# A change to a kernel

A Trainium2 kernel in raw Bass. Each change is traced through the code before it is run; then its result is given, and at the end why.

## The inputs

From the reference program:

~~~python
kernel_name = 'mk_vit_tower_cls_d1_tok_img512_r4_966690'
~~~

The reference program's inputs, by name, type and shape:

~~~text
x: float32 [8, 3, 224, 224]
cls_tok: float32 [1, 1, 128]
L0_tok_W: float32 [128, 48]
L0_tok_b: float32 [128]
L0_tok_cls: float32 [1, 1, 128]
L0_attn_Wqkv: float32 [384, 128]
L0_attn_bqkv: float32 [384]
L0_attn_Wproj: float32 [128, 128]
L0_attn_bproj: float32 [128]
L0_ffn_Wg: float32 [128, 16]
L0_ffn_bg: float32 [16]
L0_ffn_We: float32 [16, 128, 128]
L0_ffn_be: float32 [16, 128]
~~~

## The kernel

This version passes the check below. Parts that the changes do not touch are left out, as marked.

~~~python
from contextlib import ExitStack
from itertools import chain, zip_longest
import concourse.bass as bass
from concourse import mybir
F32 = mybir.dt.float32
BF16 = mybir.dt.bfloat16
U32 = mybir.dt.uint32
F32R = mybir.dt.float32r
ALU = mybir.AluOpType
ACT = mybir.ActivationFunctionType
AX = mybir.AxisListType
ds = bass.ds
B = 8
IMG, PATCH = 224, 4
GRID = IMG // PATCH
NP_ = GRID * GRID
N = NP_ + 2
C = 128
FEAT = 3 * PATCH * PATCH
HEADS, HD = 8, 16
GH = B * HEADS
EXPERTS = 16
P = 128
NT = -(-N // P)
LAST = N - P * (NT - 1)
GROUPS = [(g, min(4, NT - 4 * g)) for g in range(-(-NT // 4))]
NG = len(GROUPS)
EPS = 1e-5
SCALE = HD ** -0.5
THETA = 10000.0
CW = 448
NC = N // CW
CHUNKS = [(c * CW, CW if c < NC - 1 else N - CW * (NC - 1)) for c in range(NC)]
CMAX = CHUNKS[-1][1]
HALF = 1570
STRIPS = 2 * NT
BW = 504
UW = 2 * BW
UPH = -(-STRIPS * HALF // UW)
SLOTS = 3
RING = 6
# ... lines 42 to 51 left out
def strips_begun(columns):
    return min(STRIPS, -(-columns // HALF))
# ... lines 54 to 57 left out
A_KINDS = ["embed", "rows", "value", "query", "key"]
A_PIECES = [(kind, i) for kind in A_KINDS for i in range(1 if kind == "rows" else NG)]
NA = len(A_PIECES)
# ... lines 61 to 64 left out
def lay(*runs):
    at = {}
# ... lines 67 to 79 left out
assert sum(len(at) for at in A_AT.values()) == sum(parts_of(*piece) for piece in A_PIECES)
assert sum(len(at) for at in C_AT.values()) == sum(parts_of(*piece) for piece in C_PIECES)
# ... lines 82 to 100 left out
PARTS_ = 2
Q_PARTS = [0, 0, 1]
K_PARTS = [0, 1, 0]
ROWS_AT = [0, HD, 2 * HD + 2]
SHIFT_AT = 2 * HD
SHIFT_ROWS = 2
KS = 3 * HD + SHIFT_ROWS
TILE = 64
NQ = 2 * HALF
NSH = NT * P
LOADS = 2 * (2 * 3 + 1)
# ... lines 112 to 114 left out
QSPAN = [(0, 2), (2, 4), (4, 6), (6, NC)]
# ... lines 116 to 118 left out
SAFE = 60.0
def wait_apart(engine, sem, count, passed):
    engine.wait_ge(sem, count)
    engine.sem_inc(passed, 1)
def rows_of(t):
    return LAST if t == NT - 1 else P
def vit_tower(nc, io, out):
    def dram(name, shape, dt=F32):
        return nc.dram_tensor(name, shape, dt, kind="Internal").ap()
    qk_s = dram("qk_scratch", (B, 2, PARTS_, C, N))
    h_s = dram("h_scratch", (B, P, NT, C))
    v_s = dram("v_scratch", (B, P, HEADS, NT, HD))
    o_s = dram("o_scratch", (GH, P, OW))
    shift_s = dram("shift_scratch", (GH, SHIFT_ROWS, NSH))
# ... lines 133 to 135 left out
    def following(b, k=1):
        if isinstance(b, int):
            return b + k
        return nc.s_assert_within(b + k, k, B - 1, skip_runtime_bounds_check_because="the If around it sees to it")
    def previous(b):
        return nc.s_assert_within(b - 1, 0, B - 2, skip_runtime_bounds_check_because="the If around it sees to it")
    ctx = ExitStack()
    with ctx:
        def sb(name, shape, dt=F32):
            return ctx.enter_context(nc.sbuf_tensor(name, shape, dt))
        def sem(name):
            return ctx.enter_context(nc.semaphore(name))
        WE = sb("WE", [TILE + FK, C])
        WQK = sb("WQK", [C, 2, C])
        BQK = sb("BQK", [C, 4])
        WV = sb("WV", [C, C])
        BV = sb("BV", [P, C])
        COS = sb("COS", [C, N])
        SIN = sb("SIN", [C, N])
# ... lines 155 to 160 left out
        HSUM = sb("HSUM", [C, HEADS])
        ss = sb("ss", [C, 2])
        nrm = sb("nrm", [C, 2])
        ab = sb("ab", [C, 2])
        bound = sb("bound", [C, 4])
        hq = sb("hq", [1, 3 * HEADS])
        flag = sb("flag", [1, 1], U32)
        DX = sb("DX", [C, N])
        XS, DEN, SUMS = DX[0:3 + FEAT, :], DX, DX[64:64 + 4 * HEADS, 0:OW]
        H = sb("H", [P, NT, C])
        XN = sb("XN", [P, NT, C])
        WROW, sq = XN[:, 0:2, :], XN[:, 2, :]
        NUM = XN[:, :, :].rearrange("p t c -> p (t c)")[:, 0:N]
        XNT = sb("XNT", [C, SPAN])
        XR = XNT[0:FK, :]
        XS2, XR2 = DX[TILE:TILE + FK, :], XNT[TILE:TILE + FK, :]
        VRES = sb("VRES", [P, NT * C])
        V = VRES[:, :].rearrange("p (h t d) -> p h t d", h=HEADS, d=HD)
        H1 = VRES[:, :].rearrange("p (t c) -> p t c", c=C)
        PARTS = sb("PARTS", [C, PARTS_, N])
        QM, KM = PARTS[0:KR, 0, :], PARTS[0:KR, 1, :]
# ... lines 182 to 185 left out
        QB = sb("QB", [C, CMAX])
        QSH = sb("QSH", [C, CMAX])
# ... lines 188 to 191 left out
        NHL = sb("NHL", [P, SHIFT_ROWS, NT])
# ... lines 193 to 207 left out
        KA = [sb(f"KA{i}", [P, N]) for i in range(2)]
        QA = [sb(f"QA{i}", [P, NQ]) for i in range(2)]
        VH = [sb(f"VH{i}", [P, NT, HD]) for i in range(2)]
        VX = [sb(f"VX{i}", [P, NT, 2 * HD]) for i in range(2)]
        E = sb("E", [P, EW])
        OB = sb("OB", [P, JW])
        S = [ctx.enter_context(nc.psum_tensor(f"S{i}", [P, 2, 512], F32)) for i in range(SLOTS)]
        PO = [ctx.enter_context(nc.psum_tensor(f"PO{i}", [P, 512], F32)) for i in range(2)]
        RT = QB[TILE:TILE + NT, 0:P]
        RT_ROWS = QB[TILE:TILE + FK, 0:P]
        WX = [WS[TILE:TILE + FK, :], gb[TILE:TILE + FK, :]]
# ... lines 219 to 227 stand in the diff
        weights_in = sem("weights_in")
        consts = sem("consts")
        rows_set = sem("rows_set")
        zeros_ready = sem("zeros_ready")
        shift_zeroed = sem("shift_zeroed")
        bound_step = sem("bound_step")
        exp_loaded = sem("exp_loaded")
        passed = sem("passed")
        pixels_in = sem("pixels_in")
        a_issued = sem("a_issued")
        a_drained = sem("a_drained")
        a_chain = sem("a_chain")
        folded = sem("folded")
        rstd_ready = sem("rstd_ready")
# ... lines 242 to 247 stand in the diff
        xs_copied = sem("xs_copied")
        side_ready = sem("side_ready")
        side_turned = sem("side_turned")
        parts_ready = sem("parts_ready")
        h_stored = sem("h_stored")
        v_stored = sem("v_stored")
        qk_stored = sem("qk_stored")
# ... lines 255 to 261 left out
        qk_in = [sem(f"qk_in{i}") for i in range(2)]
        v_in = [sem(f"v_in{i}") for i in range(2)]
# ... lines 264 to 288 left out
        def _(sp):
            for s, v in ((scores, 1), (used, 2 * STRIPS), (v_staged, 1), (o_out[0], 1), (o_out[1], 1),
# ... lines 291 to 296 left out
                sp.sem_inc(s, v)
# ... lines 298 to 301 left out
            for dst, src, arrived in ((WE[0:FK, :], io["w_embed"], embed_in), (ident[:], io["ident"], embed_in),
                             (WROW, io["w_row"], early_in),
                             (BQK[:, 0:2], io["b_qk"], early_in), (BQK[0:C:2, 2:4], io["b_qk"][1:C:2, :], early_in),
                             (BQK[1:C:2, 2:4], io["b_qk"][0:C:2, :], early_in), (HSUM[:], io["head_sum"], early_in),
# ... lines 306 to 312 left out
                sp.dma_start(dst, src).then_inc(arrived, 16)
            sp.wait_ge(zeros_ready, 1)
            sp.dma_start(shift_s.rearrange("g r n -> (g r n)").rearrange("(p f) -> p f", p=P),
                         VRES[:, 0:GH * SHIFT_ROWS * NSH // P]).then_inc(shift_zeroed, 16)
# ... lines 317 to 319 left out
            def store_h(a, g=None, u=0):
                wait_apart(sp, a_drained, NA * a + NG, passed)
                for i, (t0, t1) in enumerate(QUARTERS):
                    paced(g, u + PACE * i)
                    sp.dma_start(h_s[a, :, t0:t1, :], H[:, t0:t1, :]).then_inc(h_stored, 16)
            def store_rows(a):
                wait_apart(sp, a_drained, NA * a + NG + 1, passed)
                sp.dma_start(rows_s[a].rearrange("(t p) -> t p", p=P), RT).then_inc(rows_stored, 16)
            def load_rows(a, g=None, u=0):
                paced(g, u)
                wait_apart(sp, rows_stored, 16 * a + 16, passed)
                sp.dma_start(XR[:, 0:N], rows_s[a, 0:N].partition_broadcast(FK)).then_inc(rows_in, 16)
            def store_v(a, g=None, u=0):
                wait_apart(sp, a_drained, NA * a + 2 * NG + 1, passed)
                for i in range(4):
                    paced(g, u + PACE * i)
                    sp.dma_start(v_s[a, :, 2 * i:2 * i + 2, :, :], V[:, 2 * i:2 * i + 2, :, :]).then_inc(v_stored, 16)
            def store_parts(a, side, g=None, u=0):
                for i, (c0, c1) in enumerate(QSPAN):
                    wait_apart(sp, parts_ready, 2 * NC * a + NC * side + c1, passed)
                    x, y = CHUNKS[c0][0], CHUNKS[c1 - 1][0] + CHUNKS[c1 - 1][1]
                    for p in range(PARTS_):
                        paced(g, u + PACE * (2 * i + p))
                        sp.dma_start(qk_s[a, side, p, :, x:y], PARTS[:, p, x:y]).then_inc(qk_stored, 16)
            def rows(a, head, side, p):
                return qk_s[a, side, p, ds(head * HD, HD), :]
            def find_maxima(a):
                sp.wait_ge(qk_stored, 256 * a + 256)
                sp.wait_ge(v_stored, 64 * a + 64)
                wait_apart(sp, shift_zeroed, 16, passed)
                with sp.Fori(0, HEADS) as head:
                    sp.wait_ge(m_reduced, MPI * a + NT * NMAX * head + 1)
                    for i in range(3):
                        sp.dma_start(QM[i * HD:(i + 1) * HD, :], rows(a, head, 0, Q_PARTS[i])).then_inc(m_loaded, 16)
                        sp.dma_start(KM[i * HD:(i + 1) * HD, :], rows(a, head, 1, K_PARTS[i])).then_inc(m_loaded, 16)
                    sp.wait_ge(m_split, HEADS * a + head + 1)
                    with nc.allow_non_contiguous_dma(reason="a column of maxima becomes a row"):
                        for r in range(SHIFT_ROWS):
                            sp.dma_start(shift_s[ds(HEADS * a + head, 1), r, :].rearrange("g (t p) -> p (g t)", p=P),
                                         NHL[:, r, :]).then_inc(m_stored, 16)
                wait_apart(sp, m_stored, 32 * HEADS * a + 32 * HEADS + 32, passed)
            def load_queries(a, head, par, g=None):
                comps = slice(head * HD, (head + 1) * HD)
                sp.dma_start(VH[par][:], v_s[a, :, head, :, :]).then_inc(v_in[par], 16)
                for n, base in enumerate((0, TILE)):
                    for i, at in enumerate(ROWS_AT):
                        paced(g, PACE * (3 * n + i))
                        sp.dma_start(QA[par][base + at:base + at + HD, 0:N],
                                     qk_s[a, 0, Q_PARTS[i], comps, :]).then_inc(qk_in[par], 16)
            def load_keys(a, head, par, g=None):
                comps = slice(head * HD, (head + 1) * HD)
                for n, base in enumerate((0, TILE)):
                    for i, at in enumerate(ROWS_AT):
                        paced(g, PACE * (6 + 3 * n + i))
                        sp.dma_start(KA[par][base + at:base + at + HD, :],
                                     qk_s[a, 1, K_PARTS[i], comps, :]).then_inc(qk_in[par], 16)
                    sp.dma_start(QA[par][base + SHIFT_AT:base + SHIFT_AT + SHIFT_ROWS, 0:N],
                                 shift_s[HEADS * a + head, :, 0:N]).then_inc(qk_in[par], 16)
# ... lines 378 to 389 left out
            def load_den(c, turn, g=None, u=0):
                wait_apart(sp, inverse_stored, 16 * turn + 16, passed)
                for half in range(2):
                    for j in range(4):
                        q = HALF * half + JW * j
                        w = min(J_WIDTHS[j], N - q)
                        paced(g, u + PACE * (4 * half + j))
                        sp.dma_start(DEN[:, q:q + w],
                                     r_s[c, :, j, JW * half:JW * half + w][:, None, :].to_broadcast([HEADS, HD, w])
                                     ).then_inc(den_in, 16)
            def load_residual(c, g=None, u=0):
                for i, (t0, t1) in enumerate(QUARTERS):
                    paced(g, u + PACE * i)
                    sp.dma_start(H[:, t0:t1, :], h_s[c, :, t0:t1, :]).then_inc(h_in, 16)
            def load_attention(c, g=None, u=0):
                for half in range(2):
                    for j in range(4):
                        q = HALF * half + JW * j
                        w = min(J_WIDTHS[j], N - q)
                        paced(g, u + PACE * (4 * half + j))
                        sp.dma_start(NUM[:, q:q + w],
# ... lines 411 to 416 left out
            def store_out(c, turn, g=None, u=0):
                wait_apart(sp, c_drained, NCP * turn + NCP, passed)
                for i, (t0, t1) in enumerate(QUARTERS):
                    t1 = min(t1, NT - 1)
                    paced(g, u + PACE * i)
                    sp.dma_start(out[c, P * t0:P * t1, :].rearrange("(t p) c -> p t c", p=P),
                                 H1[:, t0:t1, :]).then_inc(out_stored, 16)
                sp.dma_start(out[c, P * (NT - 1):N, :], H1[0:LAST, NT - 1, :]).then_inc(out_stored, 16)
            sp.sem_inc(rows_stored, 16)
            sp.sem_inc(rows_in, 16)
            sp.wait_ge(h_copied, NG)
# ... lines 428 to 447 stand in the diff
                    if h == MAXIMA_AT[0]:
                        with sp.If(b + (1 - needed) * B < B - 1):
                            find_maxima(following(b))
                    if h < HEADS - 1:
                        wait_apart(sp, scores, UPH * g + 1, passed)
                        wait_apart(sp, v_staged, g + 1, passed)
                        load_queries(b, h + 1, (h + 1) % 2, g)
                        if h == ROUTE_HEAD:
                            with sp.If(b > 0):
                                load_expert(b)
                        load_keys(b, h + 1, (h + 1) % 2, g)
                    else:
                        with sp.If(b < B - 1):
                            wait_apart(sp, scores, UPH * g + 1, passed)
                            wait_apart(sp, v_staged, g + 1, passed)
                            sp.wait_ge(qk_stored, 256 * b + 512)
                            sp.wait_ge(v_stored, 64 * b + 128)
                            load_queries(following(b), 0, 0, g)
                            load_keys(following(b), 0, 0, g)
                    if h == 1:
                        with sp.If(b < B - 1):
                            store_rows(following(b))
                        with sp.If(b > 0):
                            load_sums(previous(b), b, g, 28)
                        with sp.If(b < B - 1):
                            load_rows(following(b), g, 44)
                    if h == 2:
                        with sp.If(b < B - 1):
                            wait_apart(sp, xs_ready, NG + b + 1, passed)
                        with sp.If(b > 0):
                            store_inverse(previous(b), b)
                            load_den(previous(b), b, g, 28)
                    if h == 6:
                        with sp.If(b < B - 2):
# ... lines 482 to 486 left out
                    if h == 1:
                        with sp.If(b < B - 1):
                            store_h(following(b), g, 44)
                    if h == 2:
                        with sp.If(b < B - 1):
                            wait_apart(sp, h_stored, 64 * b + 128, passed)
                        with sp.If(b > 0):
                            load_residual(previous(b), g, 44)
                            load_attention(previous(b), g, 52)
                        with sp.If(b < B - 1):
                            store_v(following(b), g, 70)
                    if h in (3, 4):
                        with sp.If(b < B - 1):
                            store_parts(following(b), h - 3, g, 46)
                    if h == 7:
                        with sp.If(b > 0):
# ... lines 503 to 513 left out
        def _(pool):
            nc.gpsimd.memset(VRES[:], 0.0).then_inc(zeros_ready, 1)
            nc.gpsimd.memset(ones[:], 1.0).then_inc(consts, 1)
            for i in range(2):
                nc.gpsimd.memset(VX[i][:, :, HD:], 1.0).then_inc(consts, 1)
            for i in range(2):
                nc.gpsimd.memset(KA[i][:], 1.0).then_inc(rows_set, 1)
                nc.gpsimd.memset(QA[i][:, N:NQ], 0.0).then_inc(rows_set, 1)
            pool.wait_ge(weights_in, 6 * 16)
            for i in range(2 * NC):
                x, w = CHUNKS[i % NC]
                pool.wait_ge(side_ready, i + 1)
                nc.gpsimd.tensor_tensor(turned_side(i), turned_side(i), SIN[:, x:x + w], ALU.mult).then_inc(side_turned, 1)
            with pool.Fori(0, GH // 2) as pair:
                for par in range(2):
                    g = 2 * pair + par
                    wait_apart(pool, v_in[par], 16 * pair + 16, passed)
                    wait_apart(pool, used, STRIPS * g + STRIPS, passed)
                    nc.gpsimd.tensor_copy(VX[par][:, :, 0:HD], VH[par][:]).then_inc(v_staged, 1)
        @block.scalar
        def _(act):
            for g, (t, n) in enumerate(GROUPS):
                r = LAST if g == NG - 1 else P
                act.wait_ge(a_issued, g + 1)
                nc.scalar.activation(H[0:r, 4 * g:4 * g + n, :],
                                     EMBED_PS[g % 4][0:r, 0:n * C].rearrange("p (t c) -> p t c", c=C),
                                     ACT.Copy).then_inc(h_copied, 1)
            act.wait_ge(folded, 6)
            pairs = [ps.rearrange("p (c two) -> p two c", two=2) for ps in (FOLD_PS[:, C:2 * C], FOLD_PS[:, 2 * C:3 * C])]
            nc.scalar.activation(WV[0:FK, :], FOLD_PS[:, 0:C], ACT.Copy)
            nc.scalar.activation(WQK[0:FK, :, :], FOLD_PS[:, C:3 * C].rearrange("p (s c) -> p s c", c=C), ACT.Copy)
            for side in range(2):
                wx = WX[side].rearrange("p (c two) -> p two c", two=2)
                for i in range(2):
                    last = nc.scalar.activation(wx[:, i, :], pairs[side][:, 1 - i, :], ACT.Copy)
            last.then_inc(folded, 1)
            act.wait_ge(early_in, 8 * 16)
            nc.scalar.activation(sq, WROW[:, 0, :], ACT.Square, accum_out=ss[:, 0:1]).then_inc(bound_step, 1)
            act.wait_ge(bound_step, 1)
            nc.scalar.activation(sq, WROW[:, 1, :], ACT.Square, accum_out=ss[:, 1:2]).then_inc(bound_step, 1)
            nc.scalar.activation(ab[:], BQK[:, 0:2], ACT.Abs).then_inc(bound_step, 1)
            act.wait_ge(bound_step, 3)
            nc.scalar.activation(nrm[:], ss[:], ACT.Sqrt, scale=float(C)).then_inc(bound_step, 1)
            act.wait_ge(consts, 4)
            nc.scalar.activation(den[:], ones[0:1, 0:1], ACT.Exp).then_inc(exp_loaded, 1)
            for g in range(NG):
                x, y = 4 * g * P, min(N, 4 * g * P + 4 * P)
                act.wait_ge(xs_ready, g + 1)
                nc.scalar.activation(XR2[:, x:y], XR[:, x:y], ACT.Copy).then_inc(xs_copied, 1)
# ... lines 563 to 569 stand in the diff
            def exp_unit(g, u):
                act.wait_ge(scores, UPH * g + u + 2)
                if u % SLOTS == 2:
                    i = u // SLOTS - 1
                    done = strips_begun(SLOTS * UW * i) if i >= 0 else strips_begun(SLOTS * UW * (GPH - 1)) - STRIPS
                    act.wait_ge(used, STRIPS * g + done + 2 * STRIPS)
                at = u % RING * UW
                nc.scalar.activation(E[:, at:at + UW].rearrange("p (n w) -> p n w", w=BW),
                                     S[u % SLOTS][:, :, 0:BW], ACT.Exp, scale=SCALE).then_inc(probs, 1)
# ... lines 579 to 589 left out
        def _(dve):
            class Chain:
# ... lines 592 to 595 left out
                def link(self, ins, image, apart=False):
# ... lines 597 to 599 left out
                    if apart and not isinstance(count, int):
# ... lines 601 to 610 left out
            def aggregate(link, image):
# ... lines 612 to 616 left out
                link.link(nc.vector.tensor_scalar(v, v, EPS, None, ALU.add), image)
                link.link(nc.vector.tensor_scalar(NEWT[:].bitcast(U32), v.bitcast(U32), 1, None,
                                                   ALU.logical_shift_right), image)
                link.link(nc.vector.tensor_scalar(RSTD[:].bitcast(U32), NEWT[:].bitcast(U32), -1.0,
                                                   float(0x5f3759df), ALU.mult, ALU.add), image)
                for _ in range(4):
                    link.link(nc.vector.scalar_tensor_tensor(z, y, -0.5, y, ALU.mult, ALU.mult), image)
                    link.link(nc.vector.tensor_tensor(z, z, v, ALU.mult), image)
                    link.link(nc.vector.scalar_tensor_tensor(y, z, 1.5, y, ALU.add, ALU.mult), image)
            def normalise(src, g):
                for t in range(4 * g, 4 * g + GROUPS[g][1]):
                    r = rows_of(t)
                    last = nc.vector.tensor_scalar(XN[0:r, t, :], src[0:r, t, :], MV[0:r, t, 0:1],
                                                   RSTD[0:r, t:t + 1], ALU.subtract, ALU.mult)
# ... lines 631 to 634 left out
            def before_job(a, i, bank):
                kind, g = A_PIECES[i]
                later = not isinstance(a, int)
                if kind == "embed":
# ... lines 639 to 642 left out
                    dve.wait_ge(a_issued, NA * a + i + 1)
                    nc.vector.tensor_copy(H[0:r, 4 * g:4 * g + n, :], groups(bank, n)[0:r]).then_inc(a_drained, 1)
                    dve.wait_ge(a_drained, NA * a + i + 1)
                    last = statistics(H, g, n)
                    if g == NG - 1:
                        ac.link(last, a, apart=True)
                        aggregate(ac, a)
                        dve.sem_inc(rstd_ready, 1)
                elif kind == "rows":
                    dve.wait_ge(a_issued, NA * a + i + 1)
                    nc.vector.tensor_copy(RT, bank[0:NT, 0:P]).then_inc(a_drained, 1)
                elif kind == "value":
                    n = GROUPS[g][1]
                    r = LAST if g == NG - 1 else P
                    if g == 0 and not later:
                        dve.wait_ge(shift_zeroed, 16)
                    if g == 0 and later:
                        dve.wait_ge(out_stored, 80 * a)
                        dve.wait_ge(v_stored, 64 * a)
                    dve.wait_ge(a_issued, NA * a + i + 1)
                    bias = BV[0:r, :].rearrange("p (h d) -> p h d", d=HD)[:, None]
                    nc.vector.tensor_tensor(V[0:r, :, 4 * g:4 * g + n, :].rearrange("p h t d -> p t h d"),
                                            bank[0:r, 0:n * C].rearrange("p (t h d) -> p t h d", h=HEADS, d=HD),
                                            bias.to_broadcast([r, n, HEADS, HD]) if n > 1 else bias,
                                            ALU.add).then_inc(a_drained, 1)
                else:
                    side = A_KINDS.index(kind) - 3
# ... lines 670 to 672 left out
                    if g == 0 and (later or side == 1):
                        dve.wait_ge(qk_stored, 256 * a + 128 * side)
                    dve.wait_ge(a_issued, NA * a + i + 1)
                    nc.vector.tensor_scalar(QB[:, 0:w], bank[:, 0:w], BQK[:, side:side + 1], None,
                                            ALU.add).then_inc(a_drained, 1)
                    if later:
                        wait_apart(dve, a_drained, NA * a + i + 1, passed)
                    else:
                        dve.wait_ge(a_drained, NA * a + i + 1)
# ... lines 682 to 689 left out
                    last.then_inc(parts_ready, 1)
                    if g < NG - 1:
                        dve.wait_ge(parts_ready, 2 * NC * a + NC * side + g + 1)
            def scale_job(a, x, y):
                wait_apart(dve, rows_in, 16 * a + 16, passed)
                nc.vector.tensor_tensor(XR[:, x:y], XR[:, x:y], XS[:, x:y], ALU.mult).then_inc(xs_ready, 1)
            def turn_job(turn):
# ... lines 697 to 706 left out
                nc.vector.tensor_scalar(mean[:], mean[:], 1.0 / N, None, ALU.mult).then_inc(routed, 1)
            def turned(turn, g, bank):
# ... lines 709 to 716 left out
                if g == NG - 1:
                    cc.link(nc.vector.tensor_reduce(mean[:], part_sum[:], AX.X, ALU.add), turn)
                    nc.vector.tensor_scalar(mean[:], mean[:], 1.0 / N, None, ALU.mult).then_inc(routed, 1)
            def maxima_job(a):
                with dve.Fori(0, HEADS) as head:
                    n0 = MPI * a + NT * NMAX * head
                    wait_apart(dve, m_loaded, MLOADS * 16 * (HEADS * a + head + 1), passed)
                    def tile(t, r):
# ... lines 725 to 731 left out
                        nc.vector.tensor_reduce(MX[0:r, NT - 1:NT] if isinstance(t, int) else MX[0:r, ds(t, 1)],
                                                MXC[0:r, :], AX.X, ALU.max).then_inc(m_chain, 1)
# ... lines 734 to 738 left out
                    nc.vector.tensor_scalar(NM[:], MX[:], -1.0, None, ALU.mult).then_inc(m_chain, 1)
# ... lines 740 to 747 left out
            def attention_job(turn):
                dve.wait_ge(h_in, 16 * NQT * (turn + 1))
                cc.link(nc.vector.tensor_tensor(H[:], H[:], BP[:, None, :].to_broadcast([P, NT, C]), ALU.add), turn, apart=True)
                dve.wait_ge(num_in, OLOADS * 16 * (turn + 1))
                wait_apart(dve, den_in, OLOADS * 16 * (turn + 1), passed)
                nc.vector.tensor_tensor(NUM, NUM, DEN[:], ALU.mult).then_inc(attn_ready, 1)
            def after_job(turn, i, bank):
# ... lines 755 to 761 left out
                if kind == "project":
                    nc.vector.tensor_tensor(H1[0:r, 4 * g:4 * g + n, :], groups(bank, n)[0:r],
                                            H[0:r, 4 * g:4 * g + n, :], ALU.add).then_inc(c_drained, 1)
# ... lines 765 to 769 left out
                elif kind == "route":
                    nc.vector.tensor_tensor(logits[:], bank[0:1, 0:EXPERTS], BG[:], ALU.add).then_inc(c_drained, 1)
# ... lines 772 to 774 left out
                    nc.vector.tensor_scalar(negm[:], top[:, 0:1], -1.0, None, ALU.mult).then_inc(routed, 1)
                elif kind == "gate":
                    cc.link(nc.vector.tensor_copy(gcol[:], bank[:, 0:1]), turn)
                    nc.vector.tensor_scalar(gb[:], bank[:, 4:4 + C], gcol[:], None, ALU.mult).then_inc(c_drained, 1)
                    dve.wait_ge(c_drained, NCP * turn + i + 1)
                    nc.vector.tensor_tensor(H1[:, 0:NT - 1, :], H1[:, 0:NT - 1, :],
                                            gb[:, None, :].to_broadcast([P, NT - 1, C]), ALU.add)
                    cc.link(nc.vector.tensor_tensor(H1[0:LAST, NT - 1, :], H1[0:LAST, NT - 1, :], gb[0:LAST, :],
                                                    ALU.add), turn)
                else:
                    nc.vector.scalar_tensor_tensor(H1[0:r, 4 * g:4 * g + n, :], groups(bank, n)[0:r], gcol[0:r, :],
                                                   H1[0:r, 4 * g:4 * g + n, :], ALU.mult, ALU.add).then_inc(c_drained, 1)
# ... lines 787 to 795 left out
            nc.vector.memset(MV[:], 1.0).then_inc(consts, 1)
            dve.wait_ge(consts, 4)
            dve.wait_ge(embed_in, 32)
            nc.vector.tensor_copy(WE[TILE:TILE + FK, :], WE[0:FK, :])
            dve.wait_ge(pixels_in, 32)
            for half in range(2):
                x, y = NP_ // 2 * half, (NP_ // 2, N)[half]
                nc.vector.tensor_copy(XS2[:, x:y], XS[:, x:y]).then_inc(doubled, 1)
            nc.vector.tensor_reduce(wmean[:], WE[0:FK, :], AX.X, ALU.add).then_inc(folded, 1)
            dve.wait_ge(folded, 1)
            nc.vector.tensor_scalar(wmean[:], wmean[:], 1.0 / C, None, ALU.mult).then_inc(folded, 1)
            dve.wait_ge(folded, 2)
            nc.vector.tensor_scalar(WEC, WE[0:FK, :], wmean[:], None, ALU.subtract).then_inc(folded, 1)
            def first_statistics(g):
                dve.wait_ge(h_copied, g + 1)
                statistics(H, g, GROUPS[g][1]).then_inc(a_drained, 1)
            for g in range(2):
                first_statistics(g)
            dve.wait_ge(folded, 4)
# ... lines 815 to 836 stand in the diff
            def first_scale(g):
                x, w = 4 * g * P, min(N - 4 * g * P, 4 * P)
                dve.wait_ge(spread, g + 1)
# ... lines 840 to 848 stand in the diff
                if i < 2 * NC:
# ... lines 850 to 857 stand in the diff
                    side, (x, w) = j // NC, CHUNKS[j % NC]
                    near = near_side(j)
# ... lines 860 to 865 stand in the diff
                    ac.link(nc.vector.tensor_scalar(hi.bitcast(U32), near.bitcast(U32), TOP12, None, ALU.bitwise_and), 0)
                    nc.vector.tensor_tensor(lo, near, hi, ALU.subtract).then_inc(parts_ready, 1)
            dve.wait_ge(bound_step, 10)
            needed = dve.value_load(flag[0:1, 0:1], min_val=0, max_val=1)
            with dve.If(needed > 0):
                maxima_job(0)
            assert ac.k <= A_STEPS
            if ac.k < A_STEPS:
                dve.sem_inc(a_chain, A_STEPS - ac.k)
            with dve.Fori(0, B) as b:
# ... lines 876 to 879 left out
                for h in range(HEADS):
                    a_at, c_at = A_AT.get(h, {}), C_AT.get(h, {})
                    if h == MAXIMA_AT[0]:
                        with dve.If(b + (1 - needed) * B < B - 1):
                            maxima_job(following(b))
                    if h == 2:
                        with dve.If(b > 0):
                            den_job(b)
                            dve.sem_inc(passed, 1)
                    if h == 3:
                        with dve.If(b > 0):
                            attention_job(b)
                            dve.sem_inc(passed, 1)
                    for half in range(2):
                        if half == 1 and h == 1:
                            with dve.If(b < B - 1):
                                scale_job(following(b), 0, N)
                                dve.sem_inc(passed, 1)
                        if half == 1 and h == 5:
                            with dve.If(b > 0):
                                turn_job(b)
                                dve.sem_inc(passed, 1)
                        a_half, c_half = pieces_in(a_at, 1 - half), pieces_in(c_at, 1 - half)
                        if half == 1 and h == 3:
                            with dve.If(b < B - 1):
                                wait_apart(dve, v_stored, 64 * b + 128, passed)
                        if c_half:
                            with dve.If(b > 0):
                                for i in c_half:
                                    after_job(b, i, PO[1 - half])
                                dve.sem_inc(passed, 1)
                        if a_half:
                            with dve.If(b < B - 1):
                                for i in a_half:
                                    before_job(following(b), i, PO[1 - half])
                                dve.sem_inc(passed, 1)
# ... lines 916 to 921 left out
            for i in range(NCP):
                if i == NG:
                    normalise(H1, 0).then_inc(xn2_ready, 1)
                    for g in range(NG):
                        turned(B, g, S[g % 2][:, 0, :])
                after_job(B, i, PO[i % 2])
        @block.tensor
        def _(pe):
            def tiles(kind, g, part):
                return range(4 * g + part, 4 * g + part + 1)
            def before_piece(a, i, bank, part):
                kind, g = A_PIECES[i]
                if part == 0:
                    if kind == "embed" and g == 0:
                        pe.wait_ge(pixels_in, 32 * a + 32)
                    elif kind == "rows":
                        pe.wait_ge(rstd_ready, a + 1)
                    elif kind == "value":
                        if isinstance(a, int) and a == 0:
                            pe.wait_ge(xs_ready, g + 1)
                        elif g == 0:
# ... lines 943 to 945 left out
                elif kind in ("embed", "value"):
                    for t in tiles(kind, g, part):
                        r, at = rows_of(t), (t % 4) * C
                        if kind == "embed":
                            last = nc.tensor.matmul(bank[0:r, at:at + C], XS[:, t * P:t * P + r], WE[0:FK, :],
                                                    start=True, stop=True)
                        else:
                            last = nc.tensor.matmul(bank[0:r, at:at + C], XR[:, t * P:t * P + r], WV[0:FK, :],
                                                    start=True, stop=True)
                else:
                    side = A_KINDS.index(kind) - 3
                    s, w = CHUNKS[g]
                    w0 = w // 4 * 2
                    x, y = (0, w0) if part == 0 else (w0, w)
                    last = nc.tensor.matmul(bank[:, x:y], WQK[0:FK, side, :], XR[:, s + x:s + y], start=True, stop=True)
                if part == parts_of(kind, g) - 1:
                    last.then_inc(a_issued, 1)
            def after_piece(turn, i, bank, part):
# ... lines 964 to 967 left out
                elif kind == "gate":
# ... lines 969 to 972 left out
                else:
                    if part == 0 and kind == "project" and g == 0:
                        pe.wait_ge(attn_ready, turn + 1)
                    for t in tiles(kind, g, part):
                        r, at = rows_of(t), (t % 4) * C
                        src, w = (NUM, WP) if kind == "project" else (XNT, WS)
                        for y in range(0, r, 32):
                            m = min(32, r - y)
                            last = nc.tensor.matmul(bank[y:y + m, at:at + C], src[:, t * P + y:t * P + y + m], w[:],
# ... lines 982 to 984 left out
            def turn(g, bank):
# ... lines 986 to 988 left out
                for t in range(4 * g, 4 * g + GROUPS[g][1]):
                    r, at = rows_of(t), (t % 4) * C
                    last = nc.tensor.transpose(bank[:, at:at + r], XN[0:r, t, :], ident[0:r, 0:r])
# ... lines 992 to 1000 left out
                            nc.tensor.matmul(PO[1][0:r, 0:WMAX], MQ[:, 0:r], KM[:, MAX_AT[c]:MAX_AT[c] + WMAX],
                                             start=True, stop=True).then_inc(m_scored, 1)
                    with pe.Fori(0, NT - 1) as t:
                        tile(t, P)
                    tile(NT - 1, LAST)
                wait_apart(pe, m_reduced, MPI * a + MPI + 1, passed)
            def pieces(bank):
                x, y = bank * BW, min((bank + 1) * BW, STRIPS * HALF)
# ... lines 1009 to 1017 stand in the diff
                left, right = ([(n, *piece) for piece in pieces(2 * u + n)] for n in range(2))
                for n, k, q, at, w in filter(None, chain.from_iterable(zip_longest(left, right))):
                    kt, rows_, q0 = k % NT, slice(TILE * n, TILE * n + KS), k // NT * HALF + q
                    r = rows_of(kt)
                    last = nc.tensor.matmul(S[u % SLOTS][0:r, n, at:at + w],
                                            KA[par][rows_, kt * P:kt * P + r].bitcast(F32R),
                                            QA[par][rows_, q0:q0 + w].bitcast(F32R), start=True, stop=True)
                last.then_inc(scores, 1)
            def pv(b, h, k):
# ... lines 1027 to 1029 left out
                pe.wait_ge(probs, UPH * g + -(-(k + 1) * HALF // UW))
# ... lines 1031 to 1034 left out
                for j in range(4):
# ... lines 1036 to 1038 left out
                    for c0, c1 in spans:
                        to = c0 - k * HALF - JW * j
                        last = nc.tensor.matmul(PO[half][32 * j:32 * j + 32, to:to + c1 - c0], VX[par][0:r, kt, :],
                                                E[0:r, c0 % EW:c0 % EW + c1 - c0], start=kt == 0 and c0 == x,
# ... lines 1043 to 1046 left out
            def first_embedding(g, part):
                t, x, w = 4 * g + part, (XS, XS2)[g % 2], (WE[0:FK, :], WE[TILE:TILE + FK, :])[g % 2]
# ... lines 1049 to 1052 left out
            for g in range(0, NG, 2):
# ... lines 1054 to 1058 left out
                        if part < GROUPS[i][1]:
                            first_embedding(i, part)
                if g == 0:
                    pe.wait_ge(folded, 3)
                    nc.tensor.transpose(WECT_PS, WEC, ident[0:FK, 0:FK]).then_inc(folded, 1)
                if g == 4:
                    pe.wait_ge(folded, 5)
                    pe.wait_ge(early_in, 8 * 16)
# ... lines 1067 to 1077 stand in the diff
            def spread_row(t):
                g = t // 4
                last = nc.tensor.matmul(SPREAD_PS[g % 2][:, (t % 4) * P:(t % 4) * P + P],
                                        ident[TILE:TILE + FK, TILE + t:TILE + t + 1].to_broadcast([FK, FK]), RT_ROWS,
                                        start=True, stop=True)
                if t in (4 * g + 3, NT - 1):
# ... lines 1084 to 1089 stand in the diff
                    pe.wait_ge(a_drained, NG + 1 + g - 1)
                for part in range(GROUPS[g][1]):
                    before_piece(0, NG + 1 + g, PO[g % 2], part)
                    if 4 * g + 8 + part < NT:
                        spread_row(4 * g + 8 + part)
            pe.wait_ge(xs_copied, NG)
            pe.wait_ge(bound_step, 8)
# ... lines 1097 to 1103 stand in the diff
            pe.wait_ge(bound_step, 10)
            needed = pe.value_load(flag[0:1, 0:1], min_val=0, max_val=1)
            with pe.If(needed > 0):
# ... lines 1107 to 1113 stand in the diff
            for b in range(B):
                for h in range(HEADS):
                    a_at, c_at = A_AT.get(h, {}), C_AT.get(h, {})
                    def background(i):
                        bank = bank_of(i)
                        if i in c_at:
                            piece, part = c_at[i]
                            if b > 0:
# ... lines 1122 to 1126 left out
                        if i in a_at:
                            piece, part = a_at[i]
                            if b < B - 1:
                                if part == 0:
                                    pe.wait_ge(o_out[bank], HEADS * b + h + 1 - bank + 1)
                                    if piece:
                                        pe.wait_ge(a_drained, NA * following(b) + piece)
# ... lines 1134 to 1136 left out
                    def background_over(i):
                        a_last, c_last = pieces_in(a_at, i)[-1:], pieces_in(c_at, i)[-1:]
                        if a_last:
                            if b < B - 1:
                                wait_apart(pe, a_drained, NA * following(b) + a_last[0] + 1, passed)
# ... lines 1142 to 1144 left out
                    for i in range(GPH):
                        for n in range(SLOTS):
# ... lines 1147 to 1150 left out
                            elif h < HEADS - 1:
                                qk(b, h + 1, n)
                            elif b < B - 1:
# ... lines 1154 to 1160 left out
                        if (h, i) == MAXIMA_AT:
                            if b < B - 1:
                                with pe.If(needed > 0):
# ... lines 1164 to 1166 left out
            for i in range(NCP):
                if i == NG:
                    for g in range(NG):
                        turn(g, S[g % 2][:, 0, :])
# ... lines 1171 to 1173 left out
def kernel(x, cls_tok, L0_tok_W, L0_tok_b, L0_tok_cls, L0_attn_Wqkv, L0_attn_bqkv, L0_attn_Wproj, L0_attn_bproj,
# ... lines 1175 to 1181 left out
    freqs = (1.0 / np.float32(THETA) ** (np.arange(0, HD, 2, dtype=np.float32) / np.float32(HD))).astype(np.float32)
    angles = np.outer(np.arange(N, dtype=np.float32), freqs).astype(np.float32)
    comp = np.arange(C) % HD
# ... lines 1185 to 1187 left out
    indicators = np.zeros((3, N), np.float32)
# ... lines 1189 to 1219 left out
~~~

## The check

Each version is built for the chip and then run in the instruction-level simulator with its race detector on. The run must end, and the outputs must be finite and agree with the reference within bounds. A version can fail by a data race, a semaphore race, a deadlock, NaN or inf, wrong values, a read of memory that it has not written, or a refusal by the build. The simulator fills memory that was never written with NaN and refuses most reads of bytes that still belong to an earlier tile.

## Change 1, to the kernel above

~~~diff
--- before.py
+++ after.py
@@ -219,9 +219,16 @@
         EMBED_PS = [PO[0][:, :], PO[1][:, :], S[2][:, 0, :], S[2][:, 1, :]]
         WECT_PS, FOLD_PS, ROWS_PS, BOUND_PS = S[0][:, 0, 0:FK], S[1][0:FK, 0, 0:3 * C], S[0][0:NT, 1, 0:P], S[1][0:1, 1, :]
         SPREAD_PS = [S[0][0:FK, 0, :], S[2][0:FK, 1, :]]
+        LATE = 2 * NC - 3
+        def late_near(i):
+            return NUM[:, CMAX * (i - LATE):CMAX * (i - LATE) + CHUNKS[i % NC][1]]
         def turned_side(i):
+            if i >= LATE:
+                return NUM[:, CMAX * (i - LATE + 3):CMAX * (i - LATE + 3) + CHUNKS[i % NC][1]]
             return E[:, CMAX * (i % 3):CMAX * (i % 3) + CHUNKS[i % NC][1]]
         def near_side(i):
+            if i >= LATE:
+                return (QB, QSH)[i % 2][:, 0:CHUNKS[i % NC][1]]
             return E[:, CMAX * (3 + i % 3):CMAX * (3 + i % 3) + CHUNKS[i % NC][1]]
         embed_in = sem("embed_in")
         early_in = sem("early_in")
@@ -242,6 +249,8 @@
         rows_stored = sem("rows_stored")
         rows_in = sem("rows_in")
         xs_ready = sem("xs_ready")
+        first_in = sem("first_in")
+        keys_late = [sem(f"keys_late{i}") for i in range(2)]
         doubled = sem("doubled")
         h_copied = sem("h_copied")
         spread = sem("spread")
@@ -428,20 +437,49 @@
             store_h(0)
             sp.wait_ge(xs_ready, NG)
             load_pixels(1)
+            def store_span(side, n):
+                x, y = CHUNKS[QSPAN[n][0]][0], CHUNKS[QSPAN[n][1] - 1][0] + CHUNKS[QSPAN[n][1] - 1][1]
+                for p in range(PARTS_):
+                    sp.dma_start(qk_s[0, side, p, :, x:y], PARTS[:, p, x:y]).then_inc(qk_stored, 16)
+            def first_rows(side, n, arrived):
+                wait_apart(sp, parts_ready, NC * side + QSPAN[n][1], passed)
+                x, y = CHUNKS[QSPAN[n][0]][0], CHUNKS[QSPAN[n][1] - 1][0] + CHUNKS[QSPAN[n][1] - 1][1]
+                for base in (0, TILE):
+                    for i, at in enumerate(ROWS_AT):
+                        sp.dma_start((QA, KA)[side][0][base + at:base + at + HD, x:y],
+                                     PARTS[0:HD, (Q_PARTS, K_PARTS)[side][i], x:y]).then_inc(arrived, 16)
+            def late_keys():
+                for n in (2, 3):
+                    first_rows(1, n, keys_late[n - 2])
+                for n in (2, 3):
+                    store_span(1, n)
+            sp.sem_inc(qk_in[0], 16 * LOADS)
             store_v(0)
-            store_parts(0, 0)
-            sp.wait_ge(qk_stored, 128)
-            sp.wait_ge(v_stored, 64)
             sp.wait_ge(rows_set, 4)
-            load_queries(0, 0, 0)
-            store_parts(0, 1)
+            for n in range(4):
+                first_rows(0, n, first_in)
+                store_span(0, n)
+                if n == 1:
+                    sp.wait_ge(v_stored, 64)
+                    sp.dma_start(VH[0][:], v_s[0, :, 0, :, :]).then_inc(v_in[0], 16)
             sp.wait_ge(bound_step, 10)
             needed = sp.value_load(flag[0:1, 0:1], min_val=0, max_val=1)
+            for n in range(2):
+                first_rows(1, n, first_in)
             with sp.If(needed > 0):
+                for n in range(2):
+                    store_span(1, n)
+                late_keys()
                 find_maxima(0)
+            sp.wait_ge(shift_zeroed, 16)
+            for base in (0, TILE):
+                sp.dma_start(QA[0][base + SHIFT_AT:base + SHIFT_AT + SHIFT_ROWS, 0:N],
+                             shift_s[0, :, 0:N]).then_inc(first_in, 16)
+            with sp.If(needed < 1):
+                for n in range(2):
+                    store_span(1, n)
+                late_keys()
             sp.wait_ge(qk_stored, 256)
-            sp.wait_ge(shift_zeroed, 16)
-            load_keys(0, 0, 0)
             with sp.Fori(0, B) as b:
                 for h in range(HEADS):
                     g = HEADS * b + h
@@ -563,7 +601,9 @@
             for i in range(2 * NC):
                 side = i // NC
                 act.wait_ge(a_issued, 2 * NG + 1 + i + 1)
-                if i >= 3:
+                if i >= LATE:
+                    nc.scalar.activation(late_near(i), S[i % 3][:, 0, 0:CHUNKS[i % NC][1]], ACT.Copy)
+                elif i >= 3:
                     act.wait_ge(parts_ready, i - 2)
                 nc.scalar.activation(turned_side(i), S[i % 3][:, 1, 0:CHUNKS[i % NC][1]], ACT.Identity,
                                      bias=BQK[:, 2 + side:3 + side]).then_inc(side_ready, 1)
@@ -815,22 +855,9 @@
             nc.vector.tensor_copy(WECT, WECT_PS).then_inc(folded, 1)
             for g in range(2, NG):
                 first_statistics(g)
-            dve.wait_ge(bound_step, 4)
-            nc.vector.tensor_tensor(bound[:, 0:2], nrm[:], ab[:], ALU.add).then_inc(bound_step, 1)
-            dve.wait_ge(bound_step, 5)
-            nc.vector.tensor_tensor(bound[:, 2:4], bound[:, 0:2], bound[:, 0:2], ALU.mult).then_inc(bound_step, 1)
             dve.wait_ge(a_drained, NG)
             aggregate(ac, 0)
             dve.sem_inc(rstd_ready, 1)
-            dve.wait_ge(bound_step, 7)
-            nc.vector.tensor_copy(hq[:, 0:2 * HEADS], BOUND_PS[:, 0:2 * HEADS]).then_inc(bound_step, 1)
-            dve.wait_ge(bound_step, 8)
-            nc.vector.tensor_tensor(hq[:, 2 * HEADS:], hq[:, 0:HEADS], hq[:, HEADS:2 * HEADS],
-                                    ALU.mult).then_inc(bound_step, 1)
-            dve.wait_ge(bound_step, 9)
-            nc.vector.tensor_reduce(hq[:, 0:1], hq[:, 2 * HEADS:], AX.X, ALU.max).then_inc(exp_loaded, 1)
-            dve.wait_ge(exp_loaded, 2)
-            nc.vector.tensor_scalar(flag[:], hq[:, 0:1], (SAFE / SCALE) ** 2, None, ALU.is_gt).then_inc(bound_step, 1)
             dve.wait_ge(a_issued, NG + 1)
             nc.vector.tensor_copy(RT, ROWS_PS).then_inc(a_drained, 1)
             dve.wait_ge(early_in, 8 * 16)
@@ -840,9 +867,23 @@
                 nc.vector.tensor_tensor(XR[:, x:x + w], XS[:, x:x + w], SPREAD_PS[g % 2][:, 0:w], ALU.mult
                                         ).then_inc(xs_ready, 1)
             first_scale(0)
+            dve.wait_ge(bound_step, 4)
+            nc.vector.tensor_tensor(bound[:, 0:2], nrm[:], ab[:], ALU.add).then_inc(bound_step, 1)
+            dve.wait_ge(bound_step, 5)
+            nc.vector.tensor_tensor(bound[:, 2:4], bound[:, 0:2], bound[:, 0:2], ALU.mult).then_inc(bound_step, 1)
             for g in range(NG):
                 if g < NG - 1:
                     first_scale(g + 1)
+                if g == NG - 2:
+                    dve.wait_ge(bound_step, 7)
+                    nc.vector.tensor_copy(hq[:, 0:2 * HEADS], BOUND_PS[:, 0:2 * HEADS]).then_inc(bound_step, 1)
+                    dve.wait_ge(bound_step, 8)
+                    nc.vector.tensor_tensor(hq[:, 2 * HEADS:], hq[:, 0:HEADS], hq[:, HEADS:2 * HEADS],
+                                            ALU.mult).then_inc(bound_step, 1)
+                    dve.wait_ge(bound_step, 9)
+                    nc.vector.tensor_reduce(hq[:, 0:1], hq[:, 2 * HEADS:], AX.X, ALU.max).then_inc(exp_loaded, 1)
+                    dve.wait_ge(exp_loaded, 2)
+                    nc.vector.tensor_scalar(flag[:], hq[:, 0:1], (SAFE / SCALE) ** 2, None, ALU.is_gt).then_inc(bound_step, 1)
                 before_job(0, NG + 1 + g, PO[g % 2])
             dve.wait_ge(weights_in, 6 * 16)
             for i in range(2 * NC + 1):
@@ -850,8 +891,10 @@
                     side, (x, w) = i // NC, CHUNKS[i % NC]
                     dve.wait_ge(a_issued, 2 * NG + 1 + i + 1)
                     if i >= 3:
-                        dve.wait_ge(parts_ready, i - 2)
-                    nc.vector.scalar_tensor_tensor(near_side(i), S[i % 3][:, 0, 0:w], BQK[:, side:side + 1],
+                        dve.wait_ge(parts_ready, i - 2 if i < LATE + 2 else i - 1)
+                    if i >= LATE:
+                        dve.wait_ge(side_ready, i + 1)
+                    nc.vector.scalar_tensor_tensor(near_side(i), late_near(i) if i >= LATE else S[i % 3][:, 0, 0:w], BQK[:, side:side + 1],
                                                    COS[:, x:x + w], ALU.add, ALU.mult).then_inc(a_drained, 1)
                 if i > 0:
                     j = i - 1
@@ -860,6 +903,7 @@
                     hi, lo = PARTS[:, 0, x:x + w], PARTS[:, 1, x:x + w]
                     if side == 1 and x == 0:
                         dve.wait_ge(qk_stored, 128)
+                        dve.wait_ge(first_in, 16 * 6 * 4)
                     dve.wait_ge(a_drained, 2 * NG + 1 + j + 1)
                     dve.wait_ge(side_turned, j + 1)
                     ac.link(nc.vector.tensor_tensor(near, near, turned_side(j), ALU.add), 0)
@@ -1009,9 +1053,18 @@
                 for k in range(x // HALF, -(-y // HALF)):
                     x0, y0 = max(x, k * HALF), min(y, (k + 1) * HALF)
                     yield k, x0 - k * HALF, x0 - x, y0 - x0
+            def g_first(b, h):
+                return isinstance(b, int) and b == 0 and h == 0
             def qk(b, h, u, wait=True):
                 par = h % 2
-                if u == 0:
+                if g_first(b, h):
+                    if u == 0:
+                        pe.wait_ge(first_in, 16 * (6 * 4 + 6 * 2 + 2))
+                    last_key = min(P * ((strips_begun(UW * (u + 1)) - 1) % NT) + P, N) - 1
+                    late = next(n for n, (c0, c1) in enumerate(QSPAN) if last_key < CHUNKS[c1 - 1][0] + CHUNKS[c1 - 1][1]) - 1
+                    if late > 0 and strips_begun(UW * (u + 1)) <= NT:
+                        pe.wait_ge(keys_late[late - 1], 16 * 6)
+                elif u == 0:
                     pe.wait_ge(qk_in[par], 16 * LOADS * (HEADS // 2 * b + h // 2 + 1))
                 if wait:
                     pe.wait_ge(probs, UPI * b + UPH * h + u - 2)
@@ -1067,11 +1120,6 @@
                     nc.tensor.matmul(FOLD_PS[:, 0:C], WECT, WV[:], start=True, stop=True)
                     nc.tensor.matmul(FOLD_PS[:, C:3 * C], WECT, WQK[:, :, :].rearrange("p s c -> p (s c)"),
                                      start=True, stop=True).then_inc(folded, 1)
-            pe.wait_ge(consts, 4)
-            pe.wait_ge(bound_step, 6)
-            nc.tensor.matmul(BOUND_PS[:, 0:HEADS], bound[:, 2:3], HSUM[:], start=True, stop=True)
-            nc.tensor.matmul(BOUND_PS[:, HEADS:2 * HEADS], bound[:, 3:4], HSUM[:], start=True,
-                             stop=True).then_inc(bound_step, 1)
             before_piece(0, NG, ROWS_PS, 0)
             pe.wait_ge(h_copied, NG)
             pe.wait_ge(a_drained, NG + 1)
@@ -1084,6 +1132,11 @@
                     last.then_inc(spread, 1)
             for t in range(8):
                 spread_row(t)
+            pe.wait_ge(consts, 4)
+            pe.wait_ge(bound_step, 6)
+            nc.tensor.matmul(BOUND_PS[:, 0:HEADS], bound[:, 2:3], HSUM[:], start=True, stop=True)
+            nc.tensor.matmul(BOUND_PS[:, HEADS:2 * HEADS], bound[:, 3:4], HSUM[:], start=True,
+                             stop=True).then_inc(bound_step, 1)
             pe.wait_ge(folded, 7)
             for g in range(NG):
                 if g >= 2:
@@ -1097,7 +1150,7 @@
             for i in range(2 * NC):
                 side, (x, w) = i // NC, CHUNKS[i % NC]
                 if i >= 3:
-                    pe.wait_ge(a_drained, 2 * NG + 1 + i - 2)
+                    pe.wait_ge(a_drained, 2 * NG + 1 + min(i - 2, LATE))
                     pe.wait_ge(side_ready, i - 2)
                 nc.tensor.matmul(S[i % 3][:, 0, 0:w], WQK[0:FK, side, :], XR[:, x:x + w], start=True, stop=True)
                 nc.tensor.matmul(S[i % 3][:, 1, 0:w], WX[side], XR2[:, x:x + w], start=True, stop=True).then_inc(a_issued, 1)
@@ -1107,7 +1160,6 @@
                 pe.wait_ge(a_drained, NA)
                 maxima(0)
             pe.wait_ge(side_ready, 2 * NC)
-            pe.wait_ge(a_drained, NA)
             pe.wait_ge(weights_in, 6 * 16)
             for u in range(SLOTS):
                 qk(0, 0, u, wait=False)
~~~

### Trace

1. Hunks in order.
 - Buffers: `LATE = 11`, `late_near` and a late `turned_side` in NUM, a late `near_side` in QB/QSH.
 - Semaphores `first_in`, `keys_late[0..1]`.
 - SP prologue: head 0 queries and keys go from PARTS straight to QA[0]/KA[0]; stores split by span; `qk_in[0]` gets 16*LOADS.
 - ACT chunk loop: an extra Copy of S[i%3] bank 0 for i>=11, no `parts_ready` wait there.
 - DVE: bound arithmetic moved later; chunk-loop waits and a `first_in` wait.
 - PE: `qk` waits, BOUND matmuls moved, `min(i - 2, LATE)`, `a_drained, NA` removed.

2. Constants: N=3138, NT=25, LAST=66, NG=7, NC=7 (six of 448, one of 450), CMAX=450, STRIPS=50, UPH=78, LOADS=14. QSPAN ends at columns 896, 1792, 2688, 3138. Chunks are i=0..13; late ones are 11, 12, 13.

3. NUM: late near takes columns 0..1350 and late turned 1350..2700, inside 3138. Is XN still in use? WROW and `sq` are its printed early users; both belong to ACT's Square instructions, and ACT waits `bound_step, 3` before going on to the chunk loop. The next visible writer is `load_attention`, under b > 0. The bytes are free. GpSimd multiplies the turned slice in SBUF, which is legal.

4. QB/QSH: chunk 11 uses QSH, 12 QB, 13 QSH. QB partitions from 64 hold RT, read by `spread_row`. DVE waited `spread, g + 1` for every g in `first_scale`, so those reads are over. Chunk 13 overwrites QSH, last read for j=11: `i - 2 if i < LATE + 2 else i - 1` gives `parts_ready` 12, exactly j=0..11. DVE itself issues j=11 in trip i=12, so that wait is reachable.

5. DVE reads `late_near(i)` after `side_ready, i + 1`. ACT's Copy precedes the Identity that increments on ACT's strict FIFO. For i=11 the wait is 12. ACT needs `a_issued` 15+12; PE i=11 needs `a_drained` 15+9 (chunk 8) and `side_ready` 9, both produced before DVE blocks. For i=13 PE needs `a_drained` 26, chunk 10, done in trip 10. No cycle. `min(i - 2, 11)` never cuts anything, since i-2 is at most 11.

6. `a_drained, NA` removed: may qk's S writes meet a pending read? Bank 0 of chunks 8, 9, 10 is drained by the wait of 26 at i=13. Bank 0 of chunks 11..13 is read only by ACT, and `side_ready` 14 covers it and all bank 1 reads. S is free. `maxima(0)` keeps its own `a_drained, NA`.

7. E: chunks 0..10 use E columns 0..2700, and exp unit 0 writes 0..1008. Could DVE still be reading chunk 10? PE's first qk waits `first_in` 16*38. That includes key span 1, issued after `parts_ready` 7+4=11, meaning j=10 is complete. The chain DVE, SP, DMA, PE, `scores`, ACT orders it. LATE=11 fits this exactly.

8. `first_in` counts: queries 4 spans * 6 = 24, keys 2 * 6 = 12, shift 2, total 38, PE's number. DVE's `first_in, 16 * 6 * 4` = 384 could be met by wrong increments only if key loads were issued first. They wait for `parts_ready` 9, which DVE reaches after that wait. The threshold is therefore unambiguous. With `qk_stored, 128` (side 0: 4*2 DMAs) it also protects PARTS from side 1 overwriting.

9. Late keys: `last_key` 1791 (kt=13) needs span 1 only; kt=14 ends at 1919, span 2, late=1, `keys_late[0]`; kt=21 ends at 2815, span 3, `keys_late[1]`. Each carries 6 DMAs, 96. Can u skip a value of `strips_begun`? A unit adds 1008 columns, less than 1570, so each of 1..25 appears; 25 appears at u=37. Later units need no new wait. Columns from 1792 are disjoint from those read by earlier tiles.

10. Other consumers: `qk_in[0]` gets 224 in place of head 0's 14 DMAs, so head 2's 448 is right. `v_in[0]` receives one VH load after `v_stored` 64. The KA/QA memsets are covered by `rows_set, 4`; KA's ones at rows 32, 33 remain. `shift_s[0]` is zeroed or filled before its load. `qk_stored` totals 8+8 DMAs, 256.

11. Bound chain: `bound_step` 4 from ACT; DVE 5 and 6 after `first_scale(0)`; PE 7 after eight spread rows; DVE copy 8, product 9, flag 10 at g=5. `first_scale(0)` needs only spread 1, issued before PE's bound wait; `first_scale(1)` needs spread 2, also before. No cycle. BOUND_PS is S[1] bank 1; spread uses S[0] bank 0 and S[2] bank 1. PE keeps `bound_step, 8` before chunk 1 overwrites S[1]. PE's waits before ROWS_PS went away: the remaining `h_copied, NG` and `a_drained, NG + 1` protect S[2], and `folded, 5` protects WECT_PS in S[0].

12. SP order: SP waits `bound_step` 10 after query spans; DVE sets that before the chunks. The needed<1 branch issues late keys with `parts_ready` 13 and 14, independent of PE's `qk`. PE blocks on `keys_late` only in the loop. No deadlock.

13. PARTS next use: image 1's query pieces wait on PE's `a_issued`. Are the `keys_late` reads of PARTS over? PE waited both in head 0, before a query piece could be issued; the exact head of that piece is in left-out lines.

14. The needed>0 branch: `find_maxima(0)` writes QM/KM, which are PARTS, after `qk_stored, 256` but without waiting for `first_in` or `keys_late`. Is that a race? Those loads precede the stores on SP's queue. The Trainium skill's DMA page says that within one queue of one engine a later completion means earlier descriptors have finished reading; a detector might not grant this. It matters only if the flag is 1, which needs a score bound above 60/SCALE; the drawn values are not printed. A guard of that kind suggests ordinary inputs stay below it.

15. Weighing: the riskiest new access on the usual path is exp writing E over the rope chunks, closed by `first_rows(1, 1)` waiting `parts_ready` 11 and PE waiting `first_in` 608. The remaining doubt is the maxima branch. The forecast is a pass.

Verdict before the run: it passes the check (chance of passing: 83 in 100).

### Result

The version passed the check. It also gave the right result on a Trainium2 chip.

## Why change 1 passed

A near version failed with a semaphore race:

~~~text
SemaphoreRace: PE (I-16397) waits for semaphore $120 keys_late >= 96, which can be met by SP (I-277) (incremented it to 16), SP (I-278) (incremented it to 32), SP (I-279) (incremented it to 48), SP (I-280) (incremented it to 64), SP (I-281) (incremented it to 80), SP (I-282) (incremented it to 96) and also by SP (I-285) (incremented it to 112), SP (I-286) (incremented it to 128), SP (I-287) (incremented it to 144), SP (I-288) (incremented it to 160), SP (I-289) (incremented it to 176), SP (I-290) (incremented it to 192): on hardware the wait may pass after either.
~~~

From that version to this one:

~~~diff
--- before.py
+++ after.py
@@ -251,5 +251,5 @@
         xs_ready = sem("xs_ready")
         first_in = sem("first_in")
-        keys_late = sem("keys_late")
+        keys_late = [sem(f"keys_late{i}") for i in range(2)]
         doubled = sem("doubled")
         h_copied = sem("h_copied")
@@ -451,5 +451,5 @@
             def late_keys():
                 for n in (2, 3):
-                    first_rows(1, n, keys_late)
+                    first_rows(1, n, keys_late[n - 2])
                 for n in (2, 3):
                     store_span(1, n)
@@ -1064,5 +1064,5 @@
                     late = next(n for n, (c0, c1) in enumerate(QSPAN) if last_key < CHUNKS[c1 - 1][0] + CHUNKS[c1 - 1][1]) - 1
                     if late > 0 and strips_begun(UW * (u + 1)) <= NT:
-                        pe.wait_ge(keys_late, 16 * 6 * late)
+                        pe.wait_ge(keys_late[late - 1], 16 * 6)
                 elif u == 0:
                     pe.wait_ge(qk_in[par], 16 * LOADS * (HEADS // 2 * b + h // 2 + 1))
~~~

The easiest place to break is head 0 starting its scores before all key columns have arrived in `KA[0]`. `qk` lets early units run on two key spans, then waits for spans 2 and 3 separately. `first_rows(1, n, keys_late[n - 2])` gives each late span its own semaphore: two bases times three `ROWS_AT` entries, six DMAs, 96. `pe.wait_ge(keys_late[late - 1], 16 * 6)` is therefore the full count of exactly one span.

In the near version both spans incremented one `keys_late`, and PE waited `16 * 6 * late`. Its message names `keys_late >= 96`, met by SP I-277 to I-282 (16 to 96) and also by I-285 to I-290 (112 to 192). Between the two sets SP waited only for `parts_ready`, not for the first set to land, so increments of the later span could fill the count while a DMA of the earlier one was still writing keys. The message states the checker's rule. The Trainium skill's DMA page gives the same for the chip: a semaphore shared by DMAs in flight can reach its count before the earlier one has landed, because engines finish independently. It asks for one semaphore per in-flight slot.

`first_in` stays shared, yet DVE's 384 is safe: key rows need `parts_ready` 9, which comes after DVE's own wait. PE's 608 is the total of all 38 DMAs.

The trace in hindsight. The forecast was right. Step 9 decided it: "Each carries 6 DMAs, 96", with kt=14 the first tile on `keys_late[0]` and kt=21 the first on `keys_late[1]`. It did not ask what a single shared semaphore would do, which is the near version's fault; step 8 asked that of `first_in` and closed it correctly. Step 13 rested on left-out lines for the head of image 1's first query piece; the pass and the chip run show no fault there. Step 14's doubt, `find_maxima(0)` overwriting PARTS without a wait on `first_in` or `keys_late`, still stands in this version and stays open: whether the run took that branch is not shown, so it counts as not run.

To carry over. When a load is split so that a consumer can start on part of it, check that each intermediate wait is the full count of its own semaphore, or that the later DMAs sharing the semaphore cannot be issued until that wait has passed or the increments it counts have all arrived.
